# Cross-attention, sigmoid-gated residual and RMS norm with split fp32 matmuls

A Trainium2 kernel in raw Bass, and a series of changes to it. Each change is traced through the code, then its result is given.

The kernel projects 800 rows of `x` to queries, attends over 722 context rows for each of 8 batches, projects the result back, gates it with a sigmoid and normalises the sum. Each fp32 operand of a large product is split: the Scalar queue rounds it into a `_hi` buffer, the Vector queue subtracts to get a `_lo` buffer, and the tensor queue sums three products in PSUM. Weights alternate between two slots, and the context is staged in `ct_stage` and `cn_stage`, the latter in two parts (row tiles 0 to 2, then 3 to 5). All five queues run side by side, and only counting semaphores order them: `cn_in` for loads, `cn_hi_done` and `cn_lo_done` for the two halves of a split, `w_used` for weights consumed. During attention the tensor queue fills its gaps with the matmuls of `gate_x`, whose sums in banks `GXB` and `GXB + 1` are copied into `acc` once per batch.

## The inputs

The reference program's inputs, by name, type and shape:

~~~text
x: float32 [8, 100, 1024]
ctx_1024: float32 [8, 722, 512]
L0_xattn_W_mem: float32 [1024, 512]
L0_xattn_W_gate: float32 [1024, 2048]
L0_xattn_b_gate: float32 [1024]
L0_xattn_norm_w: float32 [1024]
~~~

## The kernel

This version passes the check below.

~~~python
from contextlib import ExitStack
import concourse.bass as bass
from concourse import mybir
B, N, D = 8, 100, 1024
M, C = 722, 512
P = 128
R = B * N
H = R // 2
KD, KC = D // P, C // P
MT = M // P
ML = M - MT * P
MH = M // 2
BANK = 512
WB = KD * P
EPS = 1e-6
NH = H // N
GROUPS = ((0, NH), (NH, NH // 2), (NH + NH // 2, NH // 2))
J_MEM = 0
J_GX = J_MEM + KD // 2
J_MC = J_GX + KD
J_G2 = J_MC + KD // 2
STEPS = 2 * KD
PARTS = STEPS + 1
def build(nc, xT, ctxT, ctxN, w_mem, w_gate_x, w_mem_t, w_gate_mc, b_gate, norm_w, outT):
    F32, F32R = mybir.dt.float32, mybir.dt.float32r
    ALU, ACT, AX = mybir.AluOpType, mybir.ActivationFunctionType, mybir.AxisListType
    top = ExitStack()
    with top:
        def sb(scope, name, shape, dt=F32):
            return scope.enter_context(nc.sbuf_tensor(name, shape, dt))
        def sem(name):
            return top.enter_context(nc.semaphore(name))
        act_hi = sb(top, "act_hi", [P, KD, R], F32R)
        act_lo = sb(top, "act_lo", [P, KD, R], F32R)
        q_hi = sb(top, "q_hi", [P, KC, R], F32R)
        q_lo = sb(top, "q_lo", [P, KC, R], F32R)
        acc = sb(top, "acc", [P, KD, R])
        w_stage = sb(top, "w_stage", [P, 2, WB])
        w_hi = [sb(top, f"w_hi{i}", [P, WB], F32R) for i in range(2)]
        w_lo = [sb(top, f"w_lo{i}", [P, WB], F32R) for i in range(2)]
        ident = sb(top, "ident", [N, N])
        bias_t = sb(top, "bias_t", [P, KD])
        norm_t = sb(top, "norm_t", [P, KD])
        top_score = sb(top, "top_score", [N, 2])
        neg_top = sb(top, "neg_top", [N, 1])
        row_sum = sb(top, "row_sum", [N, 1])
        row_inv = sb(top, "row_inv", [N, 1])
        with ExitStack() as attn:
            ct_stage = sb(attn, "ct_stage", [P, KC, M])
            cn_stage = sb(attn, "cn_stage", [P, MT + 1, C])
            ct_hi = sb(attn, "ct_hi", [P, KC, M], F32R)
            ct_lo = sb(attn, "ct_lo", [P, KC, M], F32R)
            cn_hi = sb(attn, "cn_hi", [P, MT + 1, C], F32R)
            cn_lo = sb(attn, "cn_lo", [P, MT + 1, C], F32R)
            qb_hi = sb(attn, "qb_hi", [P, KC, N], F32R)
            qb_lo = sb(attn, "qb_lo", [P, KC, N], F32R)
            probs = sb(attn, "probs", [N, M])
            pt_hi = sb(attn, "pt_hi", [P, MT + 1, N], F32R)
            pt_lo = sb(attn, "pt_lo", [P, MT + 1, N], F32R)
            pc = sb(attn, "pc", [N, C])
        mc = sb(top, "mc", [P, KD, R])
        x_again = sb(top, "x_again", [P, KD, R])
        gate = sb(top, "gate", [P, 2, H])
        square = sb(top, "square", [P, 2, H])
        square_sum = sb(top, "square_sum", [P, 2, H])
        mean_w = sb(top, "mean_w", [P, 1])
        ones = sb(top, "ones", [N, P])
        minus_half = sb(top, "minus_half", [N, B])
        rms = sb(top, "rms", [N, B])
        rms_diag = sb(top, "rms_diag", [N, B, N])
        ps = top.enter_context(nc.psum_tensor("ps", [P, 8 * BANK], F32))
        def bank(i, cols, rows=P, at=0):
            return ps[0:rows, i * BANK + at:i * BANK + at + cols]
        scores = ps[0:N, 0:2 * (BANK + 1)].rearrange("p (h m) -> p h m", h=2)[:, :, 0:MH]
        GXB, PTB, PTB5, PCB = 2, 4, 5, 6
        G2B, MSB, RIB = 4, (6, 2, 1), (7, 3, 0)
        gx_ps = ps[:, GXB * BANK:(GXB + 2) * BANK].rearrange("p (h m) -> p h m", h=2)[:, :, 0:H]
        x_in = [sem(f"x_in{k}") for k in range(KD)]
        w_first_in, x_first_in = sem("w_first_in"), sem("x_first_in")
        w_in = [sem(f"w_in{s}") for s in range(2)]
        ct_in = [sem(f"ct_in{s}") for s in range(2)]
        cn_in = [sem(f"cn_in{s}") for s in range(2)]
        const_in = sem("const_in")
        xa_in = sem("xa_in")
        stored = sem("stored")
        x_hi_done, x_lo_done = sem("x_hi_done"), sem("x_lo_done")
        w_hi_done, w_lo_done = sem("w_hi_done"), sem("w_lo_done")
        first_hi_done, first_lo_done = sem("first_hi_done"), sem("first_lo_done")
        ct_hi_done, ct_lo_done = sem("ct_hi_done"), sem("ct_lo_done")
        cn_hi_done, cn_lo_done = sem("cn_hi_done"), sem("cn_lo_done")
        q_hi_done, q_lo_done = sem("q_hi_done"), sem("q_lo_done")
        pt_hi_done, pt_lo_done = sem("pt_hi_done"), sem("pt_lo_done")
        at_hi_done, at_lo_done = sem("at_hi_done"), sem("at_lo_done")
        mc_lo_done = sem("mc_lo_done")
        w_used = sem("w_used")
        q_made = sem("q_made")
        scores_made = sem("scores_made")
        probsT_made = sem("probsT_made")
        pc_made = sem("pc_made")
        pcT_made = sem("pcT_made")
        mc_made = sem("mc_made")
        gate_made = sem("gate_made")
        mean_made = sem("mean_made")
        consts_set = sem("consts_set")
        ident_zeroed = sem("ident_zeroed")
        qb_copied = sem("qb_copied")
        top_found, neg_top_set = sem("top_found"), sem("neg_top_set")
        exp_done = sem("exp_done")
        inv_set = sem("inv_set")
        pc_scaled = sem("pc_scaled")
        gx_saved = sem("gx_saved")
        mc_saved = sem("mc_saved")
        gate_summed = sem("gate_summed")
        gate_done = sem("gate_done")
        gated, fused = sem("gated"), sem("fused")
        squared = sem("squared")
        summed = sem("summed")
        mean_copied = sem("mean_copied")
        rooted = sem("rooted")
        diag_done = sem("diag_done")
        inv_made = sem("inv_made")
        mean_w_set = sem("mean_w_set")
        out_done = [sem(f"out_done{g}") for g in range(3)]
        ct_rows = ctxT.rearrange("b c m -> (b c) m")
        cn_rows = ctxN.rearrange("b m c -> (b m) c")
        wgx_rows = w_gate_x.rearrange("t p n -> (t p) n")
        wg2_rows = w_gate_mc.rearrange("t p n -> (t p) n")
        block = top.enter_context(nc.Block())
        @block.sync
        def _(sp):
            def load_x(k):
                sp.dma_start(acc[:, k, :], xT[k * P:(k + 1) * P, :]).then_inc(x_in[k], 16)
            def load_w(j, src, slot):
                if not isinstance(j, int) or j >= 2:
                    sp.wait_ge(w_lo_done, j - 1)
                sp.dma_start(w_stage[:, slot, :], src).then_inc(w_in[slot], 16)
            def load_ctxT(b, first=False):
                for s in range(2):
                    if not first:
                        sp.wait_ge(ct_lo_done, 2 * b - 1 + s)
                    sp.dma_start(ct_stage[:, 2 * s:2 * s + 2, :],
                                 ct_rows[bass.ds(b * C + s * 2 * P, 2 * P), :]
                                 .rearrange("(k p) m -> p k m", p=P)).then_inc(ct_in[s], 16)
            def load_ctx(b, first=False):
                if not first:
                    sp.wait_ge(cn_lo_done, 2 * b - 1)
                sp.dma_start(cn_stage[:, 0:3, :], cn_rows[bass.ds(b * M, 3 * P), :]
                             .rearrange("(t p) c -> p t c", p=P)).then_inc(cn_in[0], 16)
                if not first:
                    sp.wait_ge(cn_lo_done, 2 * b)
                sp.dma_start(cn_stage[:, 3:MT, :], cn_rows[bass.ds(b * M + 3 * P, (MT - 3) * P), :]
                             .rearrange("(t p) c -> p t c", p=P)).then_inc(cn_in[1], 16)
                sp.dma_start(cn_stage[0:ML, MT, :],
                             cn_rows[bass.ds(b * M + MT * P, ML), :]).then_inc(cn_in[1], 16)
            sp.dma_start(w_stage[:, 0, 0:C], w_mem[0][:, 0:C]).then_inc(w_first_in, 16)
            sp.dma_start(acc[:, 0, 0:H], xT[0:P, 0:H]).then_inc(x_first_in, 16)
            sp.dma_start(acc[:, 0, H:R], xT[0:P, H:R]).then_inc(x_in[0], 16)
            sp.dma_start(w_stage[:, 0, C:WB], w_mem[0][:, C:WB]).then_inc(w_in[0], 16)
            load_x(1)
            load_x(2)
            load_w(1, w_mem[1], 1)
            load_x(3)
            load_x(4)
            load_x(5)
            load_w(2, w_mem[2], 0)
            load_x(6)
            load_x(7)
            load_w(3, w_mem[3], 1)
            load_ctxT(0, first=True)
            load_ctx(0, first=True)
            sp.dma_start(bias_t[:, :], b_gate).then_inc(const_in, 16)
            sp.dma_start(norm_t[:, :], norm_w).then_inc(const_in, 16)
            load_w(J_GX, w_gate_x[0], 0)
            load_w(J_GX + 1, w_gate_x[1], 1)
            def ahead(b, slot):
                load_w(J_GX + 2 + b, wgx_rows[bass.ds((b + 2) * P, P), :], slot)
                load_ctxT(b + 1)
                load_ctx(b + 1)
            with sp.Fori(0, B // 2 - 1) as i:
                b = 2 * i
                ahead(b, 0)
                ahead(b + 1, 1)
            load_w(J_MC, w_mem_t[0], 0)
            load_ctxT(B - 1)
            load_ctx(B - 1)
            load_w(J_MC + 1, w_mem_t[1], 1)
            load_w(J_MC + 2, w_mem_t[2], 0)
            load_w(J_MC + 3, w_mem_t[3], 1)
            load_w(J_G2, w_gate_mc[0], 0)
            sp.wait_ge(mc_made, 1)
            sp.dma_start(x_again[:, :, :], xT.rearrange("(k p) r -> p k r", p=P)).then_inc(xa_in, 16)
            load_w(J_G2 + 1, w_gate_mc[1], 1)
            with sp.Fori(0, KD // 2 - 1) as i:
                for u in range(2):
                    load_w(J_G2 + 2 + 2 * i + u, wg2_rows[bass.ds((2 * i + u + 2) * P, P), :], u)
            with sp.Fori(0, KD // 2) as i:
                for u in range(2):
                    load_w(J_G2 + KD + 2 * i + u, wg2_rows[bass.ds((2 * i + u) * P, P), :], u)
            out_v = outT.rearrange("(k p) r -> p k r", p=P)
            for g, (b0, n) in enumerate(GROUPS):
                for k in range(0, KD, 2):
                    sp.wait_ge(out_done[g], k + 2)
                    sp.dma_start(out_v[:, k:k + 2, b0 * N:(b0 + n) * N],
                                 acc[:, k:k + 2, b0 * N:(b0 + n) * N]).then_inc(stored, 16)
            sp.wait_ge(stored, 16 * len(GROUPS) * KD // 2)
        @block.tensor
        def _(pe):
            def three(outs, weight, stream, first, last):
                (wh, wl), done = weight, None
                for wgt, part in ((wh, 0), (wh, 1), (wl, 0)):
                    for h, o in enumerate(outs):
                        done = nc.tensor.matmul(o, wgt, stream[h][part],
                                                start=first and wgt is wh and part == 0,
                                                stop=last and wgt is wl)
                return done
            def w_tile(slot, i):
                return w_hi[slot][:, i * P:(i + 1) * P], w_lo[slot][:, i * P:(i + 1) * P]
            def halves(hi, lo, k):
                return [(hi[:, k, h * H:(h + 1) * H], lo[:, k, h * H:(h + 1) * H]) for h in range(2)]
            for k in range(KD):
                last_k = k == KD - 1
                if k == 0:
                    for h in range(2):
                        pe.wait_ge(*((x_lo_done, 1) if h else (first_lo_done, 2)))
                        for c in range(KC):
                            three([bank(c + 4 * h, H)], w_tile(0, c), halves(act_hi, act_lo, 0)[h:h + 1],
                                  True, False)
                    continue
                if k == 1 or k % 2 == 0:
                    pe.wait_ge(w_lo_done, k // 2 + 1)
                pe.wait_ge(x_lo_done, k + 1)
                if not last_k:
                    for c in range(KC):
                        done = three([bank(c, H), bank(c + 4, H)], w_tile(k // 2 % 2, k % 2 * 4 + c),
                                     halves(act_hi, act_lo, k), False, False)
                else:
                    for h in range(2):
                        for c in range(KC):
                            done = three([bank(c + 4 * h, H)], w_tile(k // 2 % 2, k % 2 * 4 + c),
                                         halves(act_hi, act_lo, k)[h:h + 1], False, True)
                            if (h, c) != (1, KC - 1):
                                done.then_inc(q_made, 1)
                if k % 2 == 1:
                    done.then_inc(w_used, 1)
            def gate_x(slot, k0, k1):
                for k in range(k0, k1):
                    last = three([bank(GXB, H), bank(GXB + 1, H)], w_tile(slot, k),
                                 halves(act_hi, act_lo, k), k == 0, k == KD - 1)
                return last
            def step(b, slot, cuts):
                def fill(i):
                    if cuts[i] < cuts[i + 1]:
                        last = gate_x(slot, cuts[i], cuts[i + 1])
                        if cuts[i + 1] == KD:
                            last.then_inc(w_used, 1)
                if cuts[1] > 0:
                    pe.wait_ge(w_lo_done, J_GX + 1 + b)
                    fill(0)
                pe.wait_ge(ct_lo_done, 2 * b + 2)
                pe.wait_ge(qb_copied, 2 * b + 2)
                for h in range(2):
                    at = h * (MH - 1)
                    for k in range(KC):
                        for lhs, rhs, part in ((qb_hi, ct_hi, 0), (qb_hi, ct_lo, 1), (qb_lo, ct_hi, 2)):
                            done = nc.tensor.matmul(bank(h, MH + 1, N), lhs[:, k, :],
                                                    rhs[:, k, at:at + MH + 1],
                                                    start=k == 0 and part == 0,
                                                    stop=k == KC - 1 and part == 2)
                    done.then_inc(scores_made, 1)
                if cuts[1] == 0:
                    pe.wait_ge(w_lo_done, J_GX + 1 + b)
                    pe.wait_ge(gx_saved, 2 * b)
                fill(1)
                pe.wait_ge(exp_done, b + 1)
                for t in range(MT + 1):
                    rows = P if t < MT else ML
                    o = bank(PTB, N, P, t * N) if t < MT else bank(PTB5, N, ML, KC * N)
                    done = nc.tensor.transpose(o, probs[:, t * P:t * P + rows], ident[:, :])
                done.then_inc(probsT_made, 1)
                fill(2)
                pe.wait_ge(pt_lo_done, b + 1)
                pe.wait_ge(cn_lo_done, 2 * b + 2)
                for t in range(MT + 1):
                    rows = P if t < MT else ML
                    for lhs, rhs, part in ((pt_hi, cn_hi, 0), (pt_hi, cn_lo, 1), (pt_lo, cn_hi, 2)):
                        done = nc.tensor.matmul(bank(PCB, C, N), lhs[0:rows, t, :], rhs[0:rows, t, :],
                                                start=t == 0 and part == 0, stop=t == MT and part == 2)
                done.then_inc(pc_made, 1)
                fill(3)
                pe.wait_ge(pc_scaled, b + 1)
                for c in range(KC):
                    done = nc.tensor.transpose(bank(PTB5, N, P, c * N), pc[:, c * P:(c + 1) * P],
                                               ident[:, :])
                done.then_inc(pcT_made, 1)
            pe.wait_ge(consts_set, 1)
            pe.wait_ge(q_lo_done, KC)
            step(0, 0, (0, 3, 5, 7, KD))
            CUTS = (0, 0, 4, 7, KD)
            step(1, 1, CUTS)
            with pe.Fori(1, B // 2) as i:
                step(2 * i, 0, CUTS)
                step(2 * i + 1, 1, CUTS)
            pe.wait_ge(at_lo_done, B)
            pe.wait_ge(gx_saved, 2 * B)
            def mc_block(q, slot, free):
                pe.wait_ge(w_lo_done, J_MC + 1 + q)
                for u in range(2):
                    if free:
                        pe.wait_ge(mc_saved, 2 * q + u - 1)
                    for k in range(KC):
                        done = three([bank(2 * u, H), bank(2 * u + 1, H)], w_tile(slot, u * KC + k),
                                     halves(q_hi, q_lo, k), k == 0, k == KC - 1)
                    done.then_inc(mc_made, 1)
            mc_block(0, 0, False)
            mc_block(1, 1, True)
            mc_block(2, 0, True)
            mc_block(3, 1, True)
            def gate_mc(t, h, slot, first=False, part=slice(0, H), psum=None):
                if part.start == 0:
                    pe.wait_ge(w_lo_done, J_G2 + 1 + t)
                if not first:
                    pe.wait_ge(gate_summed, t - 1 + (part.start > 0))
                for k in range(KD):
                    if first and slot == 0:
                        pe.wait_ge(mc_lo_done, k + 1)
                    stream = [(act_hi[:, k, h * H + part.start:h * H + part.stop],
                               act_lo[:, k, h * H + part.start:h * H + part.stop])]
                    o = bank(G2B + (slot if psum is None else psum), part.stop - part.start, P, part.start)
                    done = three([o], w_tile(slot, k), stream, k == 0, k == KD - 1)
                done.then_inc(gate_made, 1)
            def mean_square(g, late=None):
                b0, n = GROUPS[g]
                for i in range(n):
                    at = (b0 + i) % NH * N
                    o = bank(MSB[g], 1, N, i)
                    done = nc.tensor.matmul(o, square_sum[:, b0 // NH, at:at + N], mean_w[:, :],
                                            start=True, stop=late is None)
                    if late is not None:
                        done = nc.tensor.matmul(o, square[:, late, at:at + N], mean_w[:, :],
                                                start=False, stop=True)
                done.then_inc(mean_made, 1)
            def inverse(g):
                b0, n = GROUPS[g]
                pe.wait_ge(diag_done, b0 + n)
                for i in range(n):
                    done = nc.tensor.matmul(bank(RIB[g], N, P, i * N), ones[:, :], rms_diag[:, b0 + i, :],
                                            start=True, stop=True)
                done.then_inc(inv_made, 1)
            gate_mc(0, 0, 0, first=True)
            gate_mc(1, 0, 1, first=True)
            with pe.Fori(1, KD // 2) as i:
                gate_mc(2 * i, 0, 0)
                gate_mc(2 * i + 1, 0, 1)
            gate_mc(KD, 1, 0)
            pe.wait_ge(summed, KD)
            mean_square(0)
            gate_mc(KD + 1, 1, 1)
            inverse(0)
            with pe.Fori(KD // 2 + 1, STEPS // 2 - 1) as i:
                gate_mc(2 * i, 1, 0)
                gate_mc(2 * i + 1, 1, 1)
            gate_mc(STEPS - 2, 1, 0)
            gate_mc(STEPS - 1, 1, 1, part=slice(0, H // 2))
            gate_mc(STEPS - 1, 1, 1, part=slice(H // 2, H), psum=0)
            pe.wait_ge(summed, STEPS - 1)
            pe.wait_ge(squared, STEPS)
            mean_square(1, late=1)
            inverse(1)
            pe.wait_ge(squared, STEPS + 1)
            mean_square(2, late=0)
            inverse(2)
        @block.scalar
        def _(act):
            def split_w(j, slot, free=None):
                act.wait_ge(w_in[slot], 8 * (j - slot) + 16)
                if free is not None:
                    act.wait_ge(*free)
                elif not isinstance(j, int) or j >= 2:
                    act.wait_ge(w_used, j - 1)
                nc.scalar.activation(w_hi[slot][:, :], w_stage[:, slot, :], ACT.Copy).then_inc(w_hi_done, 1)
            def split_x(k):
                act.wait_ge(x_in[k], 16)
                nc.scalar.activation(act_hi[:, k, :], acc[:, k, :], ACT.Copy).then_inc(x_hi_done, 1)
            def split_ctxT(b):
                if not isinstance(b, int) or b > 0:
                    act.wait_ge(scores_made, 2 * b)
                for s in range(2):
                    act.wait_ge(ct_in[s], 16 * b + 16)
                    nc.scalar.activation(ct_hi[:, 2 * s:2 * s + 2, :], ct_stage[:, 2 * s:2 * s + 2, :],
                                         ACT.Copy).then_inc(ct_hi_done, 1)
            def split_ctx(b, part):
                if part == 0:
                    if not isinstance(b, int) or b > 0:
                        act.wait_ge(pc_made, b)
                    act.wait_ge(cn_in[0], 16 * b + 16)
                    nc.scalar.activation(cn_hi[:, 0:3, :], cn_stage[:, 0:3, :], ACT.Copy).then_inc(cn_hi_done, 1)
                else:
                    act.wait_ge(cn_in[1], 32 * b + 32)
                    nc.scalar.activation(cn_hi[:, 3:MT, :], cn_stage[:, 3:MT, :], ACT.Copy)
                    nc.scalar.activation(cn_hi[0:ML, MT, :], cn_stage[0:ML, MT, :],
                                         ACT.Copy).then_inc(cn_hi_done, 1)
            act.wait_ge(w_first_in, 16)
            nc.scalar.activation(w_hi[0][:, 0:C], w_stage[:, 0, 0:C], ACT.Copy).then_inc(first_hi_done, 1)
            act.wait_ge(x_first_in, 16)
            nc.scalar.activation(act_hi[:, 0, 0:H], acc[:, 0, 0:H], ACT.Copy).then_inc(first_hi_done, 1)
            act.wait_ge(x_in[0], 16)
            nc.scalar.activation(act_hi[:, 0, H:R], acc[:, 0, H:R], ACT.Copy).then_inc(x_hi_done, 1)
            act.wait_ge(w_in[0], 16)
            nc.scalar.activation(w_hi[0][:, C:WB], w_stage[:, 0, C:WB], ACT.Copy).then_inc(w_hi_done, 1)
            split_x(1)
            split_x(2)
            split_w(1, 1)
            split_x(3)
            split_x(4)
            split_w(2, 0)
            split_x(5)
            split_x(6)
            split_x(7)
            split_w(3, 1)
            split_ctxT(0)
            split_ctx(0, 0)
            split_ctx(0, 1)
            split_w(J_GX, 0)
            def copy_q(b):
                nc.scalar.activation(qb_hi[:, :, :], q_hi[:, :, bass.ds(b * N, N)].bitcast(F32),
                                     ACT.Copy).then_inc(qb_copied, 1)
            for h in range(2):
                for c in range(KC):
                    if (h, c) != (1, KC - 1):
                        act.wait_ge(q_made, h * KC + c + 1)
                    else:
                        act.wait_ge(w_used, KD // 2)
                    nc.scalar.activation(q_hi[:, c, h * H:(h + 1) * H], bank(c + 4 * h, H),
                                         ACT.Copy).then_inc(q_hi_done, 1)
                if h == 0:
                    act.wait_ge(q_hi_done, KC)
                    copy_q(0)
            act.wait_ge(q_hi_done, 2 * KC)
            def step(b, slot, more):
                act.wait_ge(neg_top_set, b + 1)
                nc.scalar.activation(probs[:, :].rearrange("p (h m) -> p h m", h=2), scores, ACT.Exp,
                                     bias=neg_top[:, :], scale=float(D) ** -0.5,
                                     accum_out=row_sum[:, :]).then_inc(exp_done, 1)
                split_w(J_GX + 1 + b, 1 - slot)
                if not isinstance(b, int) or b > 0:
                    split_ctx(b, 1)
                if more:
                    copy_q(b + 1)
                act.wait_ge(probsT_made, b + 1)
                nc.scalar.activation(pt_hi[:, 0:MT, :], bank(PTB, MT * N).rearrange("p (t n) -> p t n", n=N),
                                     ACT.Copy)
                nc.scalar.activation(pt_hi[0:ML, MT, :], bank(PTB5, N, ML, KC * N), ACT.Copy).then_inc(pt_hi_done, 1)
                if more:
                    split_ctxT(b + 1)
                act.wait_ge(pc_made, b + 1)
                act.wait_ge(inv_set, b + 1)
                nc.scalar.activation(pc[:, :], bank(PCB, C, N), ACT.Copy,
                                     scale=row_inv[:, :]).then_inc(pc_scaled, 1)
                act.wait_ge(pcT_made, b + 1)
                nc.scalar.activation(acc[:, bass.ds(b, 1), 0:H].rearrange("p k r -> p (k r)"), bank(GXB, H),
                                     ACT.Copy).then_inc(gx_saved, 1)
                nc.scalar.activation(q_hi[:, :, bass.ds(b * N, N)],
                                     bank(PTB5, KC * N).rearrange("p (c n) -> p c n", n=N),
                                     ACT.Copy).then_inc(at_hi_done, 1)
                if more:
                    split_ctx(b + 1, 0)
            step(0, 0, True)
            step(1, 1, True)
            with act.Fori(1, B // 2 - 1) as i:
                step(2 * i, 0, True)
                step(2 * i + 1, 1, True)
            step(B - 2, 0, True)
            step(B - 1, 1, False)
            split_w(J_MC + 1, 1)
            def mc_tile(k, u):
                act.wait_ge(mc_made, k + 1)
                src = ps[:, 2 * u * BANK:(2 * u + 2) * BANK].rearrange("p (h m) -> p h m", h=2)[:, :, 0:H]
                nc.scalar.activation(act_hi[:, bass.ds(k, 1), :].rearrange("p k (h r) -> p (k h) r", h=2), src,
                                     ACT.Copy)
                nc.scalar.activation(mc[:, bass.ds(k, 1), :].rearrange("p k (h r) -> p (k h) r", h=2), src,
                                     ACT.Copy).then_inc(mc_saved, 1)
            def mc_pair(q, slot):
                mc_tile(2 * q, 0)
                mc_tile(2 * q + 1, 1)
                split_w(J_MC + 2 + q, slot, (mc_made, 2 * q + 2))
            with act.Fori(0, KD // 4) as i:
                q = 2 * i
                mc_pair(q, 0)
                mc_pair(q + 1, 1)
            act.wait_ge(const_in, 32)
            def gate_step(t, k, h, slot, more, part=slice(0, H)):
                act.wait_ge(gate_summed, t + 1)
                nc.scalar.activation(gate[:, slot, part], gate[:, slot, part], ACT.Sigmoid,
                                     bias=bias_t[:, bass.ds(k, 1)]).then_inc(gate_done, 1)
                if more:
                    split_w(J_G2 + 2 + t, slot, (gate_made, t + 1))
                act.wait_ge(fused, t + 1)
                if not isinstance(t, int) or t >= 2:
                    act.wait_ge(summed, t - 1)
                rows = acc[:, bass.ds(k, 1), h * H + part.start:h * H + part.stop].rearrange("p k r -> p (k r)")
                nc.scalar.activation(square[:, slot, part], rows, ACT.Square).then_inc(squared, 1)
            gate_step(0, 0, 0, 0, True)
            gate_step(1, 1, 0, 1, True)
            with act.Fori(1, KD // 2) as i:
                gate_step(2 * i, 2 * i, 0, 0, True)
                gate_step(2 * i + 1, 2 * i + 1, 0, 1, True)
            with act.Fori(KD // 2, STEPS // 2 - 1) as i:
                gate_step(2 * i, 2 * i - KD, 1, 0, True)
                gate_step(2 * i + 1, 2 * i + 1 - KD, 1, 1, True)
            gate_step(STEPS - 2, KD - 2, 1, 0, False)
            gate_step(STEPS - 1, KD - 1, 1, 1, False, slice(0, H // 2))
            gate_step(STEPS, KD - 1, 1, 0, False, slice(H // 2, H))
        @block.vector
        def _(dve):
            def minus(out, whole, hi):
                return nc.vector.tensor_tensor(out, whole, hi.bitcast(F32), ALU.subtract)
            def split_w(j, slot):
                dve.wait_ge(w_hi_done, j + 1)
                minus(w_lo[slot][:, :], w_stage[:, slot, :], w_hi[slot][:, :]).then_inc(w_lo_done, 1)
            def split_x(k):
                dve.wait_ge(x_hi_done, k + 1)
                minus(act_lo[:, k, :], acc[:, k, :], act_hi[:, k, :]).then_inc(x_lo_done, 1)
            def split_ctxT(b):
                for s in range(2):
                    dve.wait_ge(ct_hi_done, 2 * b + s + 1)
                    minus(ct_lo[:, 2 * s:2 * s + 2, :], ct_stage[:, 2 * s:2 * s + 2, :],
                          ct_hi[:, 2 * s:2 * s + 2, :]).then_inc(ct_lo_done, 1)
            def split_ctx(b, part):
                dve.wait_ge(cn_hi_done, 2 * b + part + 1)
                if part == 0:
                    minus(cn_lo[:, 0:3, :], cn_stage[:, 0:3, :], cn_hi[:, 0:3, :]).then_inc(cn_lo_done, 1)
                else:
                    minus(cn_lo[:, 3:MT, :], cn_stage[:, 3:MT, :], cn_hi[:, 3:MT, :])
                    minus(cn_lo[0:ML, MT, :], cn_stage[0:ML, MT, :], cn_hi[0:ML, MT, :]).then_inc(cn_lo_done, 1)
            dve.wait_ge(first_hi_done, 1)
            minus(w_lo[0][:, 0:C], w_stage[:, 0, 0:C], w_hi[0][:, 0:C]).then_inc(first_lo_done, 1)
            dve.wait_ge(first_hi_done, 2)
            minus(act_lo[:, 0, 0:H], acc[:, 0, 0:H], act_hi[:, 0, 0:H]).then_inc(first_lo_done, 1)
            dve.wait_ge(x_hi_done, 1)
            minus(act_lo[:, 0, H:R], acc[:, 0, H:R], act_hi[:, 0, H:R]).then_inc(x_lo_done, 1)
            dve.wait_ge(w_hi_done, 1)
            minus(w_lo[0][:, C:WB], w_stage[:, 0, C:WB], w_hi[0][:, C:WB]).then_inc(w_lo_done, 1)
            split_x(1)
            split_x(2)
            split_w(1, 1)
            split_x(3)
            split_x(4)
            split_w(2, 0)
            split_x(5)
            split_x(6)
            split_x(7)
            split_w(3, 1)
            split_ctxT(0)
            split_ctx(0, 0)
            split_ctx(0, 1)
            split_w(J_GX, 0)
            def copy_q(b):
                nc.vector.tensor_copy(qb_lo[:, :, :], q_lo[:, :, bass.ds(b * N, N)]).then_inc(qb_copied, 1)
            for h in range(2):
                for c in range(KC):
                    dve.wait_ge(q_hi_done, h * KC + c + 1)
                    done = minus(q_lo[:, c, h * H:(h + 1) * H], bank(c + 4 * h, H),
                                 q_hi[:, c, h * H:(h + 1) * H]).then_inc(q_lo_done, 1)
                if h == 0:
                    dve.wait_ge(q_lo_done, KC)
                    copy_q(0)
            dve.wait_ge(q_lo_done, 2 * KC)
            def step(b, slot, more):
                for h in range(2):
                    dve.wait_ge(scores_made, 2 * b + h + 1)
                    nc.vector.reduce_max(top_score[:, h:h + 1], bank(h, MH + 1, N), AX.X).then_inc(top_found, 1)
                dve.wait_ge(top_found, 2 * b + 2)
                nc.vector.tensor_scalar(neg_top[:, :], top_score[:, 0:1], top_score[:, 1:2],
                                        -float(D) ** -0.5, ALU.max, ALU.mult).then_inc(neg_top_set, 1)
                if more:
                    copy_q(b + 1)
                split_w(J_GX + 1 + b, 1 - slot)
                if not isinstance(b, int) or b > 0:
                    split_ctx(b, 1)
                dve.wait_ge(exp_done, b + 1)
                nc.vector.reciprocal(row_inv[:, :], row_sum[:, :]).then_inc(inv_set, 1)
                dve.wait_ge(pt_hi_done, b + 1)
                minus(pt_lo[:, 0:MT, :], bank(PTB, MT * N).rearrange("p (t n) -> p t n", n=N), pt_hi[:, 0:MT, :])
                minus(pt_lo[0:ML, MT, :], bank(PTB5, N, ML, KC * N), pt_hi[0:ML, MT, :]).then_inc(pt_lo_done, 1)
                if more:
                    split_ctxT(b + 1)
                dve.wait_ge(w_used, J_GX + 1 + b)
                nc.vector.tensor_copy(acc[:, bass.ds(b, 1), H:R].rearrange("p k r -> p (k r)"),
                                      bank(GXB + 1, H)).then_inc(gx_saved, 1)
                dve.wait_ge(at_hi_done, b + 1)
                minus(q_lo[:, :, bass.ds(b * N, N)], bank(PTB5, KC * N).rearrange("p (c n) -> p c n", n=N),
                      q_hi[:, :, bass.ds(b * N, N)]).then_inc(at_lo_done, 1)
                if more:
                    split_ctx(b + 1, 0)
            step(0, 0, True)
            step(1, 1, True)
            with dve.Fori(1, B // 2 - 1) as i:
                step(2 * i, 0, True)
                step(2 * i + 1, 1, True)
            step(B - 2, 0, True)
            step(B - 1, 1, False)
            split_w(J_MC + 1, 1)
            dve.wait_ge(mc_made, 1)
            nc.vector.memset(mean_w[:, :], 1.0 / D).then_inc(mean_w_set, 1)
            nc.vector.memset(ones[:, :], 1.0).then_inc(mean_w_set, 1)
            nc.vector.memset(minus_half[:, :], -0.5).then_inc(mean_w_set, 1)
            nc.vector.memset(square_sum[:, :, :], 0.0).then_inc(mean_w_set, 1)
            def mc_tile(k, u):
                dve.wait_ge(mc_saved, k + 1)
                minus(*(a[:, bass.ds(k, 1), :].rearrange("p k r -> p (k r)") for a in (act_lo, mc, act_hi)))\
                    .then_inc(mc_lo_done, 1)
            def mc_pair(q, slot):
                mc_tile(2 * q, 0)
                mc_tile(2 * q + 1, 1)
                split_w(J_MC + 2 + q, slot)
            with dve.Fori(0, KD // 4) as i:
                q = 2 * i
                mc_pair(q, 0)
                mc_pair(q + 1, 1)
            dve.wait_ge(mean_w_set, 4)
            dve.wait_ge(const_in, 32)
            dve.wait_ge(xa_in, 16)
            def sum_squares(t, h, slot):
                dve.wait_ge(squared, t + 1)
                if not isinstance(t, int) or t > 0:
                    dve.wait_ge(summed, t)
                nc.vector.tensor_tensor(square_sum[:, h, :], square_sum[:, h, :], square[:, slot, :],
                                        ALU.add).then_inc(summed, 1)
            def gate_step(t, k, h, slot, more=True, meanwhile=None, part=slice(0, H)):
                rows, mc_rows, xa_rows = (
                    a[:, bass.ds(k, 1), h * H + part.start:h * H + part.stop].rearrange("p k r -> p (k r)")
                    for a in (acc, mc, x_again))
                g = gate[:, slot, part]
                dve.wait_ge(gate_made, t + 1)
                nc.vector.tensor_tensor(g, bank(G2B + slot, part.stop - part.start, P, part.start), rows,
                                        ALU.add).then_inc(gate_summed, 1)
                if meanwhile is not None:
                    meanwhile()
                dve.wait_ge(gate_done, t + 1)
                nc.vector.tensor_tensor(g, g, mc_rows, ALU.mult).then_inc(gated, 1)
                dve.wait_ge(gated, t + 1)
                nc.vector.tensor_tensor(rows, g, xa_rows, ALU.add).then_inc(fused, 1)
                if more:
                    split_w(J_G2 + 2 + t, slot)
            def mean_plus_eps(g):
                b0, n = GROUPS[g]
                dve.wait_ge(mean_made, g + 1)
                nc.vector.tensor_scalar(rms[:, b0:b0 + n], bank(MSB[g], n, N), EPS, None,
                                        ALU.add).then_inc(mean_copied, 1)
            def diagonals(g):
                dve.wait_ge(rooted, g + 1)
                for b in range(GROUPS[g][0], sum(GROUPS[g])):
                    nc.vector.tensor_scalar(rms_diag[:, b, :], ident[:, :], rms[:, b:b + 1], None,
                                            ALU.mult).then_inc(diag_done, 1)
            def output(k, g):
                b0, n = GROUPS[g]
                rows = acc[:, bass.ds(k, 1), b0 * N:(b0 + n) * N].rearrange("p k r -> p (k r)")
                nc.vector.scalar_tensor_tensor(rows, rows, norm_t[:, bass.ds(k, 1)], bank(RIB[g], n * N),
                                               ALU.mult, ALU.mult).then_inc(out_done[g], 1)
            gate_step(0, 0, 0, 0)
            gate_step(1, 1, 0, 1, meanwhile=lambda: sum_squares(0, 0, 0))
            with dve.Fori(1, KD // 2) as i:
                gate_step(2 * i, 2 * i, 0, 0, meanwhile=lambda: sum_squares(2 * i - 1, 0, 1))
                gate_step(2 * i + 1, 2 * i + 1, 0, 1, meanwhile=lambda: sum_squares(2 * i, 0, 0))
            sum_squares(KD - 1, 0, 1)
            mean_plus_eps(0)
            def both(t, h, slot, k):
                sum_squares(t, h, slot)
                output(k, 0)
            gate_step(KD, 0, 1, 0)
            gate_step(KD + 1, 1, 1, 1, meanwhile=lambda: sum_squares(KD, 1, 0))
            dve.wait_ge(inv_made, 1)
            with dve.Fori(KD // 2 + 1, STEPS // 2 - 1) as i:
                gate_step(2 * i, 2 * i - KD, 1, 0, meanwhile=lambda: both(2 * i - 1, 1, 1, 2 * i - KD - 2))
                gate_step(2 * i + 1, 2 * i + 1 - KD, 1, 1, meanwhile=lambda: both(2 * i, 1, 0, 2 * i - KD - 1))
            gate_step(STEPS - 2, KD - 2, 1, 0, False, lambda: both(STEPS - 3, 1, 1, KD - 4))
            output(KD - 3, 0)
            sum_squares(STEPS - 2, 1, 0)
            output(KD - 2, 0)
            gate_step(STEPS - 1, KD - 1, 1, 1, False, lambda: output(KD - 1, 0), slice(0, H // 2))
            gate_step(STEPS, KD - 1, 1, 0, False, None, slice(H // 2, H))
            mean_plus_eps(1)
            diagonals(1)
            mean_plus_eps(2)
            dve.wait_ge(inv_made, 2)
            for k in range(KD // 2):
                output(k, 1)
            diagonals(2)
            for k in range(KD // 2, KD):
                output(k, 1)
            dve.wait_ge(inv_made, 3)
            for k in range(KD):
                output(k, 2)
        @block.gpsimd
        def _(pool):
            nc.gpsimd.memset(ident[:, :], 0.0).then_inc(ident_zeroed, 1)
            pool.wait_ge(ident_zeroed, 1)
            nc.gpsimd.affine_select(out=ident[:, :], in_=ident[:, :], compare_op=ALU.not_equal, fill=1.0,
                                    base=0, pattern=[[-1, N]], channel_multiplier=1).then_inc(consts_set, 1)
            for g, (b0, n) in enumerate(GROUPS):
                pool.wait_ge(mean_copied, g + 1)
                nc.gpsimd.tensor_tensor(rms[:, b0:b0 + n], rms[:, b0:b0 + n], minus_half[:, 0:n],
                                        ALU.pow).then_inc(rooted, 1)
                if g == 0:
                    pool.wait_ge(rooted, 1)
                    for b in range(n):
                        nc.gpsimd.tensor_scalar(rms_diag[:, b, :], ident[:, :], rms[:, b:b + 1], None,
                                                ALU.mult).then_inc(diag_done, 1)
def kernel(x, ctx_1024, L0_xattn_W_mem, L0_xattn_W_gate, L0_xattn_b_gate, L0_xattn_norm_w):
    import numpy as np
    import concourse.bacc as bacc
    from concourse.bass_utils import run_bass_kernel_spmd
    x, ctx, wm, wg = (np.asarray(a) for a in (x, ctx_1024, L0_xattn_W_mem, L0_xattn_W_gate))
    wg = wg.reshape(KD, P, 2, KD, P).transpose(2, 0, 4, 3, 1)
    arrays = {
        "xT": x.reshape(R, D).T,
        "ctxT": ctx.transpose(0, 2, 1),
        "ctxN": ctx,
        "w_mem": wm.reshape(KD // 2, 2, P, C).transpose(0, 2, 1, 3).reshape(KD // 2, P, WB),
        "w_gate_x": wg[0].reshape(KD, P, WB),
        "w_mem_t": wm.reshape(KD // 2, 2, P, KC, P).transpose(0, 4, 1, 3, 2).reshape(KD // 2, P, WB),
        "w_gate_mc": wg[1].reshape(KD, P, WB),
        "b_gate": np.asarray(L0_xattn_b_gate).reshape(KD, P).T,
        "norm_w": np.asarray(L0_xattn_norm_w).reshape(KD, P).T,
    }
    arrays = {k: np.ascontiguousarray(v) for k, v in arrays.items()}
    nc = bacc.Bacc("TRN2", target_bir_lowering=False, num_devices=1)
    args = [nc.dram_tensor(k, v.shape, mybir.dt.from_np(v.dtype), kind="ExternalInput").ap()
            for k, v in arrays.items()]
    out = nc.dram_tensor("outT", (D, R), mybir.dt.float32, kind="ExternalOutput").ap()
    build(nc, *args, out)
    got = run_bass_kernel_spmd(nc, [arrays], core_ids=[0]).results[0]["outT"]
    return np.ascontiguousarray(got.T).reshape(B, N, D)
~~~

## The check

Each version is built for the chip and then run in the instruction-level simulator with its race detector on. The run must end, and the outputs must be finite and agree with the reference within bounds. A version can fail by a data race (a PSUM bank conflict among them), a semaphore race, a deadlock, NaN or inf, wrong values, a read of memory that it has not written, or a refusal by the build. The simulator fills memory that was never written with NaN and refuses most reads of bytes that still belong to an earlier tile.

## Change 1, to the kernel above

~~~diff
--- before.py
+++ after.py
@@ -464,11 +464,10 @@
                                      ACT.Copy).then_inc(at_hi_done, 1)
                 if more:
                     split_ctx(b + 1, 0)
-            step(0, 0, True)
-            step(1, 1, True)
-            with act.Fori(1, B // 2 - 1) as i:
-                step(2 * i, 0, True)
-                step(2 * i + 1, 1, True)
+            with act.Fori(0, B // 2 - 1) as i:
+                b = 2 * i
+                step(b, 0, True)
+                step(b + 1, 1, True)
             step(B - 2, 0, True)
             step(B - 1, 1, False)
             split_w(J_MC + 1, 1)
@@ -592,11 +591,10 @@
                       q_hi[:, :, bass.ds(b * N, N)]).then_inc(at_lo_done, 1)
                 if more:
                     split_ctx(b + 1, 0)
-            step(0, 0, True)
-            step(1, 1, True)
-            with dve.Fori(1, B // 2 - 1) as i:
-                step(2 * i, 0, True)
-                step(2 * i + 1, 1, True)
+            with dve.Fori(0, B // 2 - 1) as i:
+                b = 2 * i
+                step(b, 0, True)
+                step(b + 1, 1, True)
             step(B - 2, 0, True)
             step(B - 1, 1, False)
             split_w(J_MC + 1, 1)
~~~

The Scalar and Vector queues run the first two calls of `step` inside their `Fori` loops, which now start at 0, so `b` is a loop value there. Two things are to be checked: whether `split_ctx(0, 1)` runs exactly once on each queue, and whether each count of `cn_hi_done` and `cn_lo_done` still stands for the part of `cn_stage` that its waiter expects.

Both prologues still contain `split_ctx(0, 1)`. In `step` the guard is `if not isinstance(b, int) or b > 0`; with `b = 2 * i` a loop value, the first half is true on every trip, so the trip for batch 0 issues `split_ctx(b, 1)` again. Each queue runs it twice for batch 0.

On the sync queue `load_ctx(1)` waits for `cn_lo_done` at `2 * b` = 2, which the Vector prologue supplies. It then starts the DMA of batch 1 into `cn_stage[:, 3:MT, :]`, which takes `cn_in[1]` from 32 to 48. The Scalar queue's second call waits for `32 * b + 32` = 32, already met by batch 0's two DMAs, and reads the same bytes. No semaphore orders that read against the DMA, so this is a data race.

The counts are a second fault: `cn_hi_done` at 3 now marks batch 0's second part again, while the Vector queue takes 3 for batch 1's first part. That lies later, because the Vector repeat stands behind a `split_w` that waits for the Scalar `split_w` just before the racing read.

Verdict: it fails with a data race.

Result: the version failed with a data race.

~~~text
RaceCondition: Single-core race (core 0)
READ(cn_stage) without proper synchronization with prior op WRITE(cn_stage) that updates cn_in1 to 48, but this READ only waited on cn_in1 >= 32. The prior op is SDMA packets on HWDGE queue of SP (qSPDynamicHW) engines 0,1,2,3,4,5,6,7,8,9,10,11,12,13,14,15 (#27 on engine 0).
Prior Instruction I-135 :  SP DMACopy out=[dt.float32@cn_stage_set+1536:[[3072, 128], [512, 2], [1, 512]], R64[SP_bcreg0_lo:SP_bcreg0_hi]] in=[dt.float32@ctxN_set:R[SP_tmp_133][[512, 128], [65536, 2], [1, 512]], R64[SP_bcreg0_lo:SP_bcreg0_hi]] queue=qSPDynamicHW mode=Copy oob_is_err=True cce_op=AluOpType.bypass single_packet=False ant_dge_precooked=True  update:S[cn_in1]+=16
[cut]
~~~

## Change 2, to the kernel above

~~~diff
--- before.py
+++ after.py
@@ -442,8 +442,7 @@
                                      bias=neg_top[:, :], scale=float(D) ** -0.5,
                                      accum_out=row_sum[:, :]).then_inc(exp_done, 1)
                 split_w(J_GX + 1 + b, 1 - slot)
-                if not isinstance(b, int) or b > 0:
-                    split_ctx(b, 1)
+                split_ctx(b, 1)
                 if more:
                     copy_q(b + 1)
                 act.wait_ge(probsT_made, b + 1)
@@ -456,19 +455,19 @@
                 act.wait_ge(inv_set, b + 1)
                 nc.scalar.activation(pc[:, :], bank(PCB, C, N), ACT.Copy,
                                      scale=row_inv[:, :]).then_inc(pc_scaled, 1)
-                act.wait_ge(pcT_made, b + 1)
+                act.wait_ge(w_used, J_GX + 1 + b)
                 nc.scalar.activation(acc[:, bass.ds(b, 1), 0:H].rearrange("p k r -> p (k r)"), bank(GXB, H),
                                      ACT.Copy).then_inc(gx_saved, 1)
+                act.wait_ge(pcT_made, b + 1)
                 nc.scalar.activation(q_hi[:, :, bass.ds(b * N, N)],
                                      bank(PTB5, KC * N).rearrange("p (c n) -> p c n", n=N),
                                      ACT.Copy).then_inc(at_hi_done, 1)
                 if more:
                     split_ctx(b + 1, 0)
-            step(0, 0, True)
-            step(1, 1, True)
-            with act.Fori(1, B // 2 - 1) as i:
-                step(2 * i, 0, True)
-                step(2 * i + 1, 1, True)
+            with act.Fori(0, B // 2 - 1) as i:
+                b = 2 * i
+                step(b, 0, True)
+                step(b + 1, 1, True)
             step(B - 2, 0, True)
             step(B - 1, 1, False)
             split_w(J_MC + 1, 1)
@@ -552,7 +551,6 @@
             split_w(3, 1)
             split_ctxT(0)
             split_ctx(0, 0)
-            split_ctx(0, 1)
             split_w(J_GX, 0)
             def copy_q(b):
                 nc.vector.tensor_copy(qb_lo[:, :, :], q_lo[:, :, bass.ds(b * N, N)]).then_inc(qb_copied, 1)
@@ -575,8 +573,7 @@
                 if more:
                     copy_q(b + 1)
                 split_w(J_GX + 1 + b, 1 - slot)
-                if not isinstance(b, int) or b > 0:
-                    split_ctx(b, 1)
+                split_ctx(b, 1)
                 dve.wait_ge(exp_done, b + 1)
                 nc.vector.reciprocal(row_inv[:, :], row_sum[:, :]).then_inc(inv_set, 1)
                 dve.wait_ge(pt_hi_done, b + 1)
@@ -592,11 +589,10 @@
                       q_hi[:, :, bass.ds(b * N, N)]).then_inc(at_lo_done, 1)
                 if more:
                     split_ctx(b + 1, 0)
-            step(0, 0, True)
-            step(1, 1, True)
-            with dve.Fori(1, B // 2 - 1) as i:
-                step(2 * i, 0, True)
-                step(2 * i + 1, 1, True)
+            with dve.Fori(0, B // 2 - 1) as i:
+                b = 2 * i
+                step(b, 0, True)
+                step(b + 1, 1, True)
             step(B - 2, 0, True)
             step(B - 1, 1, False)
             split_w(J_MC + 1, 1)
~~~

Both `step` functions call `split_ctx(b, 1)` unconditionally in loops starting at 0, the Vector prologue drops its call, and the Scalar copy of `bank(GXB, H)` waits on `w_used` instead of `pcT_made`. Two things are to be checked: whether each `cn_hi_done` count stands for the part the Vector queue then reads, and whether `w_used` at `J_GX + 1 + b` covers the last write to `bank(GXB, H)`.

The Scalar prologue still calls `split_ctx(0, 0)` and `split_ctx(0, 1)`, taking `cn_hi_done` to 2. Its `step` for batch 0 then calls `split_ctx(b, 1)` again and writes `cn_hi[:, 3:MT, :]` a second time, on the way to count 3. The Vector queue now makes this call once, inside `step`, and waits for `2 * b + part + 1` = 2. The prologue has already met that.

Just before, the Vector `split_w(J_GX + 1 + b, 1 - slot)` waited for `w_hi_done` at 6, the Scalar `split_w` directly ahead of the second write. So the Vector queue is ordered after that `split_w` and no further, and its subtraction reads `cn_hi[:, 3:MT, :]` while the Scalar queue may be rewriting it. This is a data race. From here every `cn_hi_done` count also runs one part ahead.

At the second place `w_used` holds 4 after the projection and gains one at each batch's `k` = 7, so 5 + b marks the end of `gate_x`. The Trainium skill's TensorE page says matmuls complete in program order, so every write to `bank(GXB, H)` is covered.

Verdict: it fails with a data race.

Result: the version failed with a data race.

~~~text
RaceCondition: Single-core race (core 0)
READ(cn_hi) without proper synchronization with prior op WRITE(cn_hi) which is Activation instruction #32, but this READ is only synchronized with Activation instructions through #31.
Prior Instruction I-1617 : ACT Activation wait:S[cn_in1]>=R[Activation_tmp_1614] out=[dt.float32r@cn_hi_set+1536:[[3072, 128], [1, 1024]]] in=[dt.float32@cn_stage_set+1536:[[3072, 128], [1, 1024]], 0, 1, 0] func=ActivationFunctionType.Copy 
Current Instruction I-2092 : DVE TensorTensor wait:S[cn_hi_done]>=R[DVE_tmp_2072] out=[dt.float32r@cn_lo_set+1536:[[3072, 128], [1, 1024]]] in=[dt.float32@cn_stage_set+1536:[[3072, 128], [1, 1024]], dt.float32@cn_hi_set+1536:[[3072, 128], [1, 1024]]] op=AluOpType.subtract 
~~~

## Change 3, to the kernel above

~~~diff
--- before.py
+++ after.py
@@ -419,7 +419,6 @@
             split_w(3, 1)
             split_ctxT(0)
             split_ctx(0, 0)
-            split_ctx(0, 1)
             split_w(J_GX, 0)
             def copy_q(b):
                 nc.scalar.activation(qb_hi[:, :, :], q_hi[:, :, bass.ds(b * N, N)].bitcast(F32),
@@ -442,8 +441,7 @@
                                      bias=neg_top[:, :], scale=float(D) ** -0.5,
                                      accum_out=row_sum[:, :]).then_inc(exp_done, 1)
                 split_w(J_GX + 1 + b, 1 - slot)
-                if not isinstance(b, int) or b > 0:
-                    split_ctx(b, 1)
+                split_ctx(b, 1)
                 if more:
                     copy_q(b + 1)
                 act.wait_ge(probsT_made, b + 1)
@@ -456,19 +454,19 @@
                 act.wait_ge(inv_set, b + 1)
                 nc.scalar.activation(pc[:, :], bank(PCB, C, N), ACT.Copy,
                                      scale=row_inv[:, :]).then_inc(pc_scaled, 1)
-                act.wait_ge(pcT_made, b + 1)
+                act.wait_ge(w_used, J_GX + 1 + b)
                 nc.scalar.activation(acc[:, bass.ds(b, 1), 0:H].rearrange("p k r -> p (k r)"), bank(GXB, H),
                                      ACT.Copy).then_inc(gx_saved, 1)
+                act.wait_ge(pcT_made, b + 1)
                 nc.scalar.activation(q_hi[:, :, bass.ds(b * N, N)],
                                      bank(PTB5, KC * N).rearrange("p (c n) -> p c n", n=N),
                                      ACT.Copy).then_inc(at_hi_done, 1)
                 if more:
                     split_ctx(b + 1, 0)
-            step(0, 0, True)
-            step(1, 1, True)
-            with act.Fori(1, B // 2 - 1) as i:
-                step(2 * i, 0, True)
-                step(2 * i + 1, 1, True)
+            with act.Fori(0, B // 2 - 1) as i:
+                b = 2 * i
+                step(b, 0, True)
+                step(b + 1, 1, True)
             step(B - 2, 0, True)
             step(B - 1, 1, False)
             split_w(J_MC + 1, 1)
@@ -552,7 +550,6 @@
             split_w(3, 1)
             split_ctxT(0)
             split_ctx(0, 0)
-            split_ctx(0, 1)
             split_w(J_GX, 0)
             def copy_q(b):
                 nc.vector.tensor_copy(qb_lo[:, :, :], q_lo[:, :, bass.ds(b * N, N)]).then_inc(qb_copied, 1)
@@ -575,8 +572,7 @@
                 if more:
                     copy_q(b + 1)
                 split_w(J_GX + 1 + b, 1 - slot)
-                if not isinstance(b, int) or b > 0:
-                    split_ctx(b, 1)
+                split_ctx(b, 1)
                 dve.wait_ge(exp_done, b + 1)
                 nc.vector.reciprocal(row_inv[:, :], row_sum[:, :]).then_inc(inv_set, 1)
                 dve.wait_ge(pt_hi_done, b + 1)
~~~

Both prologues drop `split_ctx(0, 1)`, both `step` functions call it unconditionally, the Scalar loop starts at 0, and the Scalar copy of `bank(GXB, H)` waits on `w_used`. Two things are to be checked: whether `cn_hi_done` and `cn_lo_done` advance once per part of every batch on both queues, and whether `w_used` at `J_GX + 1 + b` arrives after the last `gate_x` matmul without needing that copy.

Each prologue issues `split_ctx(0, 0)`, count 1. `step` for batch b issues `split_ctx(b, 1)`, count 2b + 2, and through batch 6 `split_ctx(b + 1, 0)`, count 2b + 3. The Scalar loop covers batches 0 to 5 and the Vector loop 2 to 5, with the rest unrolled, so both counters end at 16. The Vector wait `2 * b + part + 1` names the matching Scalar part, and the tensor queue's `2 * b + 2` names its batch's second part. The sync queue's `2 * b - 1` and `2 * b` name the previous batch's two parts, so `cn_stage` is refilled after both readers. Batch 0's loads wait on neither counter. Before making count 2b + 2 the Scalar queue waits for `neg_top_set` at b + 1, which the Vector queue raises earlier in the same step than its own wait for that count, so the moved calls do not wait on each other.

`w_used` is 4 after the projection and gains one at each batch's `k` = 7, so 5 + b is batch b's last gate matmul. By the Trainium skill's TensorE page, matmuls complete in program order, so `bank(GXB, H)` is final. That matmul is in `fill(3)`, ahead of `pe.wait_ge(pc_scaled, b + 1)`, and its batch waits for `gx_saved` at most at 2b, the earlier copies (batch 0 does not wait for it). The wait therefore does not depend on the copy it guards.

Verdict: it passes the check.

Result: the version passed the check.

## Change 4, on top of change 3

~~~diff
--- before.py
+++ after.py
@@ -588,11 +588,10 @@
                       q_hi[:, :, bass.ds(b * N, N)]).then_inc(at_lo_done, 1)
                 if more:
                     split_ctx(b + 1, 0)
-            step(0, 0, True)
-            step(1, 1, True)
-            with dve.Fori(1, B // 2 - 1) as i:
-                step(2 * i, 0, True)
-                step(2 * i + 1, 1, True)
+            with dve.Fori(0, B // 2 - 1) as i:
+                b = 2 * i
+                step(b, 0, True)
+                step(b + 1, 1, True)
             step(B - 2, 0, True)
             step(B - 1, 1, False)
             split_w(J_MC + 1, 1)
~~~

The Vector queue's first two calls of `step` move into its `Fori` loop, which now starts at 0 with `b = 2 * i`. Two things are to be checked: whether `step` and the functions it calls issue the same instructions for a loop value `b` as for the integers 0 and 1, and whether the `cn_hi_done` and `cn_lo_done` counts stay in step with the Scalar queue's loop.

In the version it starts from, the Vector `step` calls `split_ctx(b, 1)` without a guard, and the Vector forms of `copy_q`, `split_w`, `split_ctxT` and `split_ctx` use `b` only in wait values and `bass.ds` offsets. The remaining branches test `more`, which is `True` here, and `part`, a literal. Trip 0 therefore issues batches 0 and 1 with slots 0 and 1, waiting for `scores_made` at 1 to 4 and for `w_used` at 5 and 6, the values the two integer calls gave. `dve.Fori(0, B // 2 - 1)` has three trips for batches 0 to 5, and 6 and 7 follow once each.

The Scalar loop also starts at 0. On both queues the prologue makes count 1, `split_ctx(b, 1)` makes 2b + 2, and `split_ctx(b + 1, 0)` makes 2b + 3, so each Vector wait meets its own Scalar part. To reach 2b + 2 the Scalar queue needs `neg_top_set` at b + 1, which Vector raises earlier in the same step. To reach 2b + 3 it needs `pc_made` at b + 1, which follows `cn_lo_done` at 2b + 2. Neither wait closes a circle.

Verdict: it passes the check.

Result: the version passed the check.
